# A change to a kernel

A Trainium2 kernel in raw Bass. Each change is traced through the code before it is run; then its result is given, and at the end why.

## The inputs

From the reference program:

~~~python
kernel_name = 'mk_rec_standalone_d1_rec_r8_0d7084'
~~~

The reference program's inputs, by name, type and shape:

~~~text
r_conts: float32 [2048, 13]
r_cates: int32 [2048, 26]
L0_rec_combs: float32 [2048, 741]
L0_rec_emb_table: float32 [12500, 64]
L0_rec_W1: float32 [3237, 1024]
L0_rec_b1: float32 [1024]
L0_rec_ln1_g: float32 [1024]
L0_rec_ln1_b: float32 [1024]
L0_rec_W2: float32 [1024, 1024]
L0_rec_b2: float32 [1024]
L0_rec_ln2_g: float32 [1024]
L0_rec_ln2_b: float32 [1024]
L0_rec_Wout: float32 [1024, 1]
L0_rec_bout: float32 [1]
~~~

## The kernel

This version passes the check below. Parts that the changes do not touch are left out, as marked.

~~~python
from contextlib import ExitStack
import numpy as np
import concourse.bass as bass
from concourse import mybir
F32 = mybir.dt.float32
F32R = mybir.dt.float32r
I32 = mybir.dt.int32
U32 = mybir.dt.uint32
ALU = mybir.AluOpType
ACT = mybir.ActivationFunctionType
P = 128
BATCH = 2048
TILES = BATCH // P
CONT = 13
CATE = 26
FIELDS = CONT + CATE
DIM = 64
VOCAB = 12500
HID = 1024
HALF = HID // 2
EPS = 1e-5
PAIR_ROW0 = FIELDS * DIM
EK = CATE * DIM // P
CC = CONT * CATE
NN = CONT * (CONT - 1) // 2
CONT_AT = CC + NN
FT = 3
PART = CONT_AT + CONT + 1 - FT * P
PART_PAD = 59
PACKED = FT * P + PART_PAD
V_AT = CONT_AT - FT * P
CATE_PAIRS = CATE * (CATE - 1) // 2
NF = 6
FK = 1
KT = EK + NF
K2 = HID // P
W2_AT = 4
W2_EARLY = 3
Y_PART = 2
Y_PARTS = K2 // Y_PART
GROUPS = ((0, 4), (4, 7), (7, 10), (10, 13))
NG = len(GROUPS)
SAMPLES = 4
QUAD = 32
E_ROWS = QUAD - CATE
E_LOW = CONT - E_ROWS
E_COLS = CONT + E_LOW
E_SLOTS = E_COLS // SAMPLES
MOVE = CATE + E_SLOTS
WIDE = MOVE * SAMPLES
STEPS = P // SAMPLES // 2
FILLS = 4
PER_FILL = STEPS // FILLS
V_TILES = (CONT + 1) // 2
V_FIRST = (V_TILES - 1, 0, 1, 2)
V_BEHIND = {9: 3, 10: 4, 11: 5}
TABLE_BEHIND = 6
V_LAST = 5
IN_FLIGHT = 4
PAIR_BREAKS = (4, 8, 13, 18)
COPIES = 4
COPY_ROWS = VOCAB // COPIES
COPY_RUN = 25
STEADY = (0, "own 1", 1, 2, 3, "factor prev", 4, "own 2", "late prev", 13, 14, "own 3", 15, 16, 17, 18, 5,
          "gram 0", 6, "gram 1", 7, "gram 2", 8, "gram 3", 9, 10, "next 0", 11, 12)
FIRST = (0, 1, 2, 3, "own 1", 4, 5, 6, "v 3", "own 2", "v 4", 7, 8, "v 5", "own 3", 9, 10, "gram 0", "gram 1", 11,
         "gram 2", "gram 3", "next 0", 12)
SECOND = (0, 1, 2, 3, "factor prev", "own 1", 13, 14, 4, "late prev", 15, 5, 6, "own 2", 16, 17, 18, 7, "own 3", 8, 9,
          "gram 0", "gram 1", 10, "gram 2", "gram 3", 11, "next 0", 12)
LAST = (0, "own 1", 1, 2, 3, "factor prev", 4, "own 2", "late prev", 13, 14, 15, "own 3", 16, 17, 18, 5,
        "gram 0", "gram 1", 6, "gram 2", 7, "gram 3", 8, 9, 10, 11, "factor", 12)
EMB_WAIT = {a: g + 1 for g, (a, b) in enumerate(GROUPS)}
def cont_at(i):
    return i * (FIELDS - 1) - i * (i - 1) // 2
def cate_at(f):
    return f * (CATE - 1) - f * (f - 1) // 2
def nn_at(i):
    return i * (CONT - 1) - i * (i - 1) // 2
def feature_tiles():
    cate0 = PAIR_ROW0 + CONT_AT
    return [(s, PAIR_ROW0 + P * s) for s in range(FT)] + [(FT + 1, cate0), (FT + 2, cate0 + P)]
def mixed_tile():
    left = CATE_PAIRS - 2 * P
    even, row = left // 16 * 16, PAIR_ROW0 + CONT_AT + 2 * P
    return [(0, CONT_AT - FT * P, PAIR_ROW0 + FT * P), (PART_PAD, even, row),
            (PART_PAD + even, left - even, row + even), (PART, PART_PAD - PART, PAIR_ROW0)]
def feature_rows():
    return np.arange(VOCAB, VOCAB + P, dtype=np.int32).reshape(P, FK)
def build(nc, conts, cates, emb, W1, b1, g1, be1, W2, b2, g2, be2, Wout, bout, rows, out):
    table = nc.dram_tensor("table_scratch", (VOCAB + P, DIM), F32, kind="Internal").ap()
    h1_dram = nc.dram_tensor("h1_scratch", (P, TILES, HID), F32, kind="Internal").ap()
    with ExitStack() as memory:
        def sb(name, shape, dt=F32, ctx=memory):
            return ctx.enter_context(nc.sbuf_tensor(name, shape, dt))
        def sem(name):
            return memory.enter_context(nc.semaphore(name))
        raw = ExitStack()
        raw_hi = [sb(f"raw_hi{k}", [P, HID], F32, raw) for k in range(KT)]
        raw_lo = [sb(f"raw_lo{k}", [P, HID], F32, raw) for k in range(KT)]
        spare = sb("spare", [P, 2 * STEPS * P], F32, raw)
        cc_dots, cc_rows = [sb(name, [P, NF * P], F32, raw)[:, 0:E_COLS * QUAD].rearrange("p (e b) -> p e b", b=QUAD)
                            for name in ("cc_dots", "cc_rows")]
        raw.close()
        w1_hi = sb("w1_hi", [P, KT, HID], F32R)
        w1_lo = sb("w1_lo", [P, KT, HID], F32R)
        g_still = sb("g_still", [P, P, QUAD], F32R)
        f_slots = sb("f_slots", [P, 2, NF, P], F32R)
        g_move = sb("g_move", [P, MOVE, P], F32R)
        x_hl = sb("x_hl", [P, 2, EK, P], F32R)
        xb = sb("xb", [P, CATE * DIM])
        dots = sb("dots", [P, CATE, QUAD])
        chosen = dots[:, :, :].rearrange("p g b -> p (g b)")[:, 0:CATE_PAIRS]
        parts = dots[:, EK:CATE, :].rearrange("p g b -> p (g b)")
        vbd = parts[:, 0:V_TILES * CONT].rearrange("p (n i) -> p n i", i=CONT)
        e_cols = parts[:, 128:128 + E_COLS]
        e_low = parts[:, 160:160 + 4 * SAMPLES]
        feats = sb("feats", [P, PACKED])
        h1_row = sb("h1_row", [P, HID])
        pairs = h1_row[:, 0:CATE * QUAD].rearrange("p (g b) -> p g b", b=QUAD)
        conts_sb = sb("conts_sb", [P, TILES * CONT])
        c1 = sb("c1", [P, CONT])
        idx_all = sb("idx_all", [P, TILES * CATE], U32)
        idx = idx_all[:, 0:2 * CATE].rearrange("p (x f) -> p x f", x=2)
        rows_sb = sb("rows_sb", [P, FK], I32)
        limit = sb("limit", [P, FK])
        last_row = sb("last_row", [P, DIM])
        last_col = sb("last_col", [DIM, 1])
        ee_bc = sb("ee_bc", [P, NN])
        ident = sb("ident", [P, P])
        small = sb("small", [P, 4 * 4])
        bn = small[:, 0:12].rearrange("p (h s) -> p h s", h=2)
        mv = small[:, 12:14]
        bout_bc = small[:, 14:15]
        st = sb("st", [P, 8])
        logit, prob = conts_sb[:, 0:TILES], conts_sb[:, TILES:2 * TILES]
        g1_col = sb("g1_col", [P, K2])
        be1_col = sb("be1_col", [P, K2])
        spare_at = [0]
        def lent(n):
            spare_at[0] += n
            return spare[:, spare_at[0] - n:spare_at[0]]
        cates_sb = lent(TILES * CATE).bitcast(I32)
        cates_f = lent(TILES * CATE)
        shift = lent(TILES * CATE)
        eT = lent(CONT)
        ee = lent(NN)[0:DIM, :]
        ones = lent(P)[0:DIM, :]
        e13 = lent(2 * DIM)[0:CONT, :].rearrange("p (a d) -> p a d", a=2)
        y_hi = w1_hi[:, 0:2, :].rearrange("p a (k b) -> p a k b", k=K2)
        y_lo = w1_lo[:, 0:2, :].rearrange("p a (k b) -> p a k b", k=K2)
        h1 = raw_hi[2:4]
        y = raw_lo[2][:, :].rearrange("p (k b) -> p k b", k=K2)
        h2 = raw_lo[3][:, :]
        w2_hi, w2_lo = w1_hi[:, W2_AT:W2_AT + K2, :], w1_lo[:, W2_AT:W2_AT + K2, :]
        n2 = raw_lo[12:14]
        a2 = raw_lo[14:16]
        r2 = raw_lo[16][:, :]
        b2_bc, g2_bc, be2_bc, wout_bc = [raw_hi[k][:, :] for k in range(12, 16)]
        def pb(name):
            return memory.enter_context(nc.psum_tensor(name, [P, 2, HALF], F32))
        acc = [pb("acc0"), pb("acc1")]
        tr = pb("tr")
        gr = pb("gr")
        cates_in = sem("cates_in")
        conts_in = sem("conts_in")
        e13_in = sem("e13_in")
        rows_in = sem("rows_in")
        last_col_in = sem("last_col_in")
        last_spread = sem("last_spread")
        last_row_done = sem("last_row_done")
        filled = sem("filled")
        table_in = [sem(f"table_in{n}") for n in range(COPIES)]
        last_rows_in = sem("last_rows_in")
        idx_step = sem("idx_step")
        idx_done = sem("idx_done")
        ident_ready = sem("ident_ready")
        w1_in = [sem(f"w1_in{k}") for k in range(KT)]
        v_rows_in = [sem(f"v_rows_in{n}") for n in range(V_TILES)]
        b1_in = sem("b1_in")
        v_in = sem("v_in")
        w1_rounded = sem("w1_rounded")
        w1_split = sem("w1_split")
        v_done = sem("v_done")
        eT_ready = sem("eT_ready")
        setup = sem("setup")
        vbd_ready = sem("vbd_ready")
        ee_ready = sem("ee_ready")
        s_ready = sem("s_ready")
        setup_done = sem("setup_done")
        gathered = [sem(f"gathered{g}") for g in range(NG)]
        trans_ready = sem("trans_ready")
        ts_hi = sem("ts_hi")
        ts_lo = sem("ts_lo")
        conts_done = sem("conts_done")
        cc_turned = sem("cc_turned")
        cc_whole = sem("cc_whole")
        feat_done = sem("feat_done")
        f_trans = sem("f_trans")
        f_hi = sem("f_hi")
        f_lo = sem("f_lo")
        gram_ready = sem("gram_ready")
        xg_hi = sem("xg_hi")
        xg_lo = sem("xg_lo")
# ... lines 204 to 241 left out
        LN_STEPS = 8
        def at(x):
            return slice(x, x + 1) if isinstance(x, int) else bass.ds(x, 1)
        block = memory.enter_context(nc.Block())
        def stands_alone(eng):
            eng.sem_inc(passed, 1)
        def last_psum():
            return gr[:, 0, 0:DIM]
        def t_bank(g):
            return (tr[:, 0, :], gr[:, 1, :])[g % 2]
        def gram_part(q, s):
            banks = (gr, tr)[q % 2][QUAD * s:QUAD * (s + 1), :, 0:PER_FILL * WIDE]
            return banks.rearrange("p u (c g s) -> p s u c g", c=PER_FILL, s=SAMPLES)[:, s, :, :, 0:CATE]
        def cc_part(q, half):
            at = slice(half * P // 2, (half + 1) * P // 2)
            banks = (gr, tr)[q % 2][at, :, 0:PER_FILL * WIDE].rearrange("p u (c w) -> p u c w", c=PER_FILL)
            to = cc_dots[at, :, :].rearrange("p e (u j) -> p u j e", u=2)
            return to[:, :, PER_FILL * q:PER_FILL * (q + 1), :], banks[:, :, :, SAMPLES * CATE:WIDE]
        def dots_part(q, s):
            to = dots[QUAD * s:QUAD * (s + 1), :, :].rearrange("p g (u j) -> p u j g", u=2)
            return to[:, :, PER_FILL * q:PER_FILL * (q + 1), :]
        def still_to(h, a, b, of):
            return g_still[DIM * h:DIM * (h + 1), :, of + 2 * a:2 * b:2].rearrange("p (j s) f -> p s j f", s=SAMPLES)
        def still_from(a, b, of):
            return x_hl[DIM * of:DIM * (of + 1), 0, a:b, :].rearrange("p k (s j) -> p s j k", s=SAMPLES)
        def still_psum(g, of):
            a, b = GROUPS[g]
            bank = t_bank(g)[DIM * of:DIM * (of + 1), 0:(b - a) * P]
            return bank.rearrange("p (k s j) -> p s j k", k=b - a, s=SAMPLES)
        def move_part(n, of, to):
            a, b = GROUPS[n]
            return (g_move[DIM * to:DIM * (to + 1), of + 2 * a:2 * b:2, :],
                    x_hl[DIM * of:DIM * (of + 1), 0, a:b, :])
        def late_view(h):
            return f_slots[:, h, FT:NF, :].rearrange("p k b -> p (k b)")
        def late_psum():
            return gr[:, 0, 0:3 * P]
        def factor_view(h):
            return f_slots[:, h, 0:FT, :].rearrange("p k b -> p (k b)")
        def factor_psum():
            return tr[:, 1, 0:FT * P]
        def tail_view(h):
            return f_slots[0:PART_PAD, h, FT, :]
        def tail_psum():
            return gr[0:PART_PAD, 0, 3 * P:4 * P]
        def sums2(par):
            return acc[par]
        def load_h1(eng, x, par):
            if not isinstance(x, int) or x >= 2:
                eng.wait_ge(t2_ready, x - 1)
                stands_alone(eng)
            eng.dma_start(h1[par][:, :], h1_dram[:, at(x), :].rearrange("p o n -> p (o n)")).then_inc(h1_in[par], 16)
        def v_rows(n):
            m = min(P, CONT * DIM - n * P)
            return raw_hi[EK + n][0:m, :] if n < NF else h1_row[0:m, :]
        @block.sync
        def _(sp):
            with nc.allow_non_contiguous_dma(reason="a row to the partitions"):
                sp.dma_start(last_col[:, :], emb[VOCAB - 1:VOCAB, :].rearrange("o d -> d o")).then_inc(last_col_in, 16)
            sp.dma_start(e13[:, 0, :], emb[0:CONT, :]).then_inc(e13_in, 16)
            def v_load(n):
                return v_rows(n), W1[n * P:n * P + v_rows(n).shape[0], :], v_rows_in[n]
            def table_copy(n):
                part = slice(n * COPY_ROWS, (n + 1) * COPY_ROWS)
                runs = [t[part, :].rearrange("(a r) d -> a (r d)", r=COPY_RUN) for t in (table, emb)]
                return runs[0], runs[1], table_in[n]
            loads = [v_load(n) for n in V_FIRST]
# ... lines 309 to 317 left out
            for n, (to, of, landed) in enumerate(loads):
# ... lines 319 to 322 left out
                if n == 2 * IN_FLIGHT:
                    sp.wait_ge(last_row_done, 1)
                    sp.dma_start(table[VOCAB:VOCAB + P, :], last_row[:, :]).then_inc(last_rows_in, 16)
                if n >= IN_FLIGHT:
                    sp.wait_ge(loads[n - IN_FLIGHT][2], 16)
# ... lines 328 to 358 left out
            sp.wait_ge(out_done, 16)
        @block.gpsimd
        def _(pool):
            nc.gpsimd.memset(ident[:, :], 0.0).then_inc(ident_ready, 1)
            pool.wait_ge(ident_ready, 1)
            nc.gpsimd.affine_select(out=ident[:, :], in_=ident[:, :], compare_op=ALU.not_equal, fill=1.0,
                                    base=0, pattern=[[-1, P]], channel_multiplier=1).then_inc(ident_ready, 1)
            def progress(x, f):
                if f == 7:
                    pool.wait_ge(f_trans, x - 1)
                    stands_alone(pool)
                elif f == 10:
                    pool.wait_ge(l_trans, x - 1)
                    stands_alone(pool)
                elif f == 14:
                    pool.wait_ge(trans_ready, NG * x)
                    stands_alone(pool)
                elif f in (21, 23, 25):
                    pool.wait_ge(gram_ready, FILLS * (x - 1) + (f - 19) // 2)
                    stands_alone(pool)
            def table_whole():
                for n in range(COPIES):
                    pool.wait_ge(table_in[n], 16)
                pool.wait_ge(last_rows_in, 16)
            def gather(x, par, first=False, tied=False):
                pool.wait_ge(idx_done, x + 1)
                stands_alone(pool)
                for g, (a, b) in enumerate(GROUPS):
                    bounded = first and g < NG - 1
                    if bounded:
                        pool.wait_ge(filled, g + 1)
                    elif first:
                        pool.wait_ge(idx_done, 2)
                        table_whole()
                    else:
                        pool.wait_ge(trans_ready, NG * (x - 1) + g + 1)
                        stands_alone(pool)
                    for f in range(2 * a, 2 * b):
                        if tied:
                            progress(x, f)
                        to = xb[:, f * DIM:(f + 1) * DIM]
                        at_row = bass.IndirectOffsetOnAxis(ap=idx[:, par, f:f + 1], axis=0)
                        if bounded:
                            done = nc.gpsimd.indirect_dma_start(out=to, out_offset=None, in_=emb, in_offset=at_row,
                                                                bounds_check=VOCAB - 1, oob_is_err=False)
                        else:
                            done = nc.gpsimd.indirect_dma_start(out=to, out_offset=None, in_=table, in_offset=at_row)
                        done.then_inc(gathered[g], 16)
            gather(0, 0, first=True)
            gather(1, 1)
            with pool.Fori(0, (TILES - 2) // 2) as i:
                for u in range(2):
                    gather(2 * i + (2 + u), u, tied=True)
            def affine2(x, par):
                pool.wait_ge(n2_ready, x + 1)
                if not isinstance(x, int) or x >= 2:
                    pool.wait_ge(logit_done, x - 1)
                nc.gpsimd.tensor_tensor(a2[par][:, :], n2[par][:, :], g2_bc, ALU.mult).then_inc(a2_mul, 1)
                pool.wait_ge(a2_mul, x + 1)
                nc.gpsimd.tensor_tensor(a2[par][:, :], a2[par][:, :], be2_bc, ALU.add).then_inc(a2_ready, 1)
            pool.wait_ge(par_in, 16 * 4)
            for x in range(2):
                affine2(x, x)
            with pool.Fori(0, (TILES - 4) // 2) as i:
                for u in range(2):
                    affine2(2 * i + (2 + u), u)
        @block.tensor
        def _(pe):
            def three(o, a, b, w, v, first, last):
                nc.tensor.matmul(o, a, w, start=first, stop=False)
                nc.tensor.matmul(o, a, v, start=False, stop=False)
                return nc.tensor.matmul(o, b, w, start=False, stop=last)
            def stationary(h, kt):
                return x_hl[:, h, kt, :] if kt < EK else f_slots[:, h, kt - EK, :]
            def half_k_tile(par, kt, h):
                return three(acc[par][:, h, :], stationary(0, kt), stationary(1, kt),
                             w1_hi[:, kt, h * HALF:(h + 1) * HALF],
                             w1_lo[:, kt, h * HALF:(h + 1) * HALF], kt == 0, kt == KT - 1)
            def transpose_group(x, g, first=False):
                a, b = GROUPS[g]
                n = 16 * 2 * (b - a)
                pe.wait_ge(gathered[g], n * x + n)
                if g >= 2:
                    pe.wait_ge(xg_lo, NG * x + g - 1)
                elif not first:
                    all_taken(x - 1)
                for kt in range(a, b):
                    last = nc.tensor.transpose(t_bank(g)[:, (kt - a) * P:(kt - a + 1) * P],
                                               xb[:, kt * P:(kt + 1) * P], ident[:, :])
                last.then_inc(trans_ready, 1)
            def all_taken(x):
                pe.wait_ge(taken_act, FILLS * x + FILLS)
                pe.wait_ge(taken_dve, FILLS * x + FILLS)
            def factor(x):
                pe.wait_ge(feat_done, x + 1)
                all_taken(x)
                for t in range(FT):
                    last = nc.tensor.transpose(tr[:, 1, t * P:(t + 1) * P], feats[:, t * P:(t + 1) * P], ident[:, :])
                last.then_inc(f_trans, 1)
            def late(x):
                pe.wait_ge(chosen_done, x + 1)
                for n, a in enumerate((CATE_PAIRS - P, 0, P)):
                    nc.tensor.transpose(gr[:, 0, n * P:(n + 1) * P], chosen[:, a:a + P], ident[:, :])
                nc.tensor.transpose(gr[0:PART_PAD, 0, 3 * P:4 * P], feats[:, FT * P:PACKED],
                                    ident[:, :]).then_inc(l_trans, 1)
            def gram(x, q, first=False):
                if q >= 2:
                    pe.wait_ge(taken_act, FILLS * x + q - 1)
                    pe.wait_ge(taken_dve, FILLS * x + q - 1)
                elif q == 1:
                    if not first:
# ... lines 470 to 490 left out
            def v_product(n):
                pe.wait_ge(v_rows_in[n], 16)
                rows_n = v_rows(n)
                for h in range(2):
                    done = nc.tensor.matmul(acc[1][0:CONT, h, :], vbd[0:rows_n.shape[0], n, :],
                                            rows_n[:, h * HALF:(h + 1) * HALF],
                                            start=n == V_FIRST[0], stop=n == V_LAST)
                if n == V_LAST:
                    done.then_inc(v_done, 1)
            v_product(V_FIRST[0])
            pe.wait_ge(ee_ready, 1)
            nc.tensor.matmul(tr[:, 1, 0:NN], ones, ee, start=True, stop=True).then_inc(s_ready, 1)
            for n in V_FIRST[1:]:
                v_product(n)
            pe.wait_ge(setup_done, 1)
            transpose_group(0, 0, first=True)
            def share(x, what, first, last):
                if what == "own 1":
                    transpose_group(x, 1, first)
                elif what == "own 2":
                    transpose_group(x, 2)
                elif what == "own 3":
                    transpose_group(x, 3)
                elif what in ("v 3", "v 4", "v 5"):
                    v_product(int(what[-1]))
                elif what in ("gram 0", "gram 1", "gram 2", "gram 3"):
                    gram(x, int(what[-1]), first)
                elif what == "factor":
                    factor(x)
                elif what == "next 0" and not last:
                    transpose_group(x + 1, 0)
                elif what == "factor prev":
                    factor(x - 1)
                elif what == "late prev":
                    late(x - 1)
            def k_tile(x, par, kt):
                if kt in EMB_WAIT:
                    pe.wait_ge(ts_lo, NG * x + EMB_WAIT[kt])
                if kt == EK:
                    pe.wait_ge(f_lo, x + 1)
                if kt == EK + FT:
                    pe.wait_ge(tail_lo, x + 1)
                for h in range(2):
                    done = half_k_tile(par, kt, h)
                if kt == KT - 1:
                    done.then_inc(acc_ready, 1)
                return done
            def iteration(x, par, order=STEADY, first=False, last=False):
                if not isinstance(x, int) or x >= 2:
                    pe.wait_ge(norm_act, x - 1)
                    pe.wait_ge(norm_dve, x - 1)
                elif x == 1:
                    pe.wait_ge(v_in, 1)
                for what in order:
                    if isinstance(what, str):
                        share(x, what, first, last)
                    elif what < EK:
                        if first:
                            pe.wait_ge(w1_split, what + 1)
                        done = k_tile(x, par, what)
                        if last:
                            done.then_inc(w1_free, 1)
                    else:
                        if isinstance(x, int) and x == 1:
                            pe.wait_ge(w1_split, what + 1)
                        k_tile(x - 1, 1 - par, what)
                if last:
                    for kt in range(EK, KT):
                        if kt == EK + 2:
                            late(x)
                            transpose2(0, 0)
                        done = k_tile(x, par, kt)
                        if kt < KT - 1:
                            done.then_inc(w1_free, 1)
                    product2(0, 0, first=True)
            def transpose2(x, par):
                t = tr if par == 0 else gr
                if isinstance(x, int) and x < 2:
                    pe.wait_ge(*((f_lo, TILES), (tail_lo, TILES))[par])
                pe.wait_ge(h1_in[par], 8 * x + 16 - 8 * par)
                if not isinstance(x, int) or x >= 2:
                    pe.wait_ge(y_ready, K2 * (x - 1))
                for k in range(K2):
                    last = nc.tensor.transpose(t[:, k // 4, (k % 4) * P:(k % 4 + 1) * P],
                                               h1[par][:, k * P:(k + 1) * P], ident[:, :])
                last.then_inc(t2_ready, 1)
# ... lines 577 to 606 left out
            iteration(0, 0, FIRST, first=True)
            iteration(1, 1, SECOND)
            iteration(2, 0)
            with pe.Fori(0, (TILES - 4) // 2) as i:
# ... lines 611 to 622 left out
        def _(act):
            def h1_store(x):
                act.wait_ge(norm_act, x + 1)
                act.wait_ge(norm_dve, x + 1)
                stands_alone(act)
                act.dma_start(h1_dram[:, at(x), :].rearrange("p o n -> p (o n)"), h1_row[:, :]).then_inc(h1_out, 16)
            act.dma_start(cates_sb, cates.rearrange("(p x) f -> p (x f)", x=TILES)).then_inc(cates_in, 16)
            act.dma_start(e13[:, 1, :], emb[0:CONT, :]).then_inc(e13_in, 16)
            def split_group(x, g):
                a, b = GROUPS[g]
                n = (b - a) * P
                act.wait_ge(trans_ready, NG * x + g + 1)
                nc.scalar.copy(x_hl[:, 0, a:b, :].rearrange("p k b -> p (k b)"), t_bank(g)[:, 0:n]).then_inc(ts_hi, 1)
            def still_copies(x, n):
                a, b = GROUPS[n]
                act.wait_ge(ts_hi, NG * x + n + 1)
                for of in range(2):
                    nc.scalar.copy(still_to(0, a, b, of), still_from(a, b, of))
            def move_copies(x, n, which=(0, 1, 2, 3)):
                for m in which:
                    to, x_hi = move_part(n, m // 2, m % 2)
                    last = nc.scalar.mul(to, x_hi, 2.0) if m % 2 else nc.scalar.copy(to, x_hi)
                if which[-1] == 3:
                    last.then_inc(xg_hi, 1)
            def gram_copies(x, n):
                still_copies(x, n)
                move_copies(x, n)
            def factor_hi(x):
                act.wait_ge(f_trans, x + 1)
                nc.scalar.copy(factor_view(0), factor_psum()).then_inc(f_hi, 1)
            def late_features_hi(x):
                act.wait_ge(l_trans, x + 1)
                nc.scalar.copy(late_view(0), late_psum()).then_inc(late_hi, 1)
            def tail_features_hi(x):
                act.wait_ge(late_lo, x + 1)
                nc.scalar.copy(tail_view(0), tail_psum()).then_inc(tail_hi, 1)
            def take_dots(x, q, first=False):
                act.wait_ge(gram_ready, FILLS * x + q + 1)
                if q == 0 and not first:
                    act.wait_ge(l_trans, x)
                for s in range(2):
                    nc.scalar.mul(dots_part(q, s), gram_part(q, s), 0.5)
                nc.scalar.copy(*cc_part(q, 0)).then_inc(taken_act, 1)
            def root(x):
                act.wait_ge(ln, LN_STEPS * x + 3)
                nc.scalar.activation(st[:, 1:2], st[:, 0:1], ACT.Sqrt).then_inc(sqrt_done, 1)
            def norm1(x, par, rooted=False):
                if not rooted:
                    root(x)
                act.wait_ge(ln, LN_STEPS * x + 8)
                act.wait_ge(chosen_done, x + 1)
                if not isinstance(x, int) or x >= 1:
                    act.wait_ge(h1_out, 16 * x)
                nc.scalar.activation(h1_row[:, 0:HALF], acc[par][:, 0, :], ACT.Identity,
                                     bias=st[:, 7:8], scale=st[:, 6:7]).then_inc(norm_act, 1)
            def w1_hi_part(k):
                act.wait_ge(w1_in[k], 16 * (len(mixed_tile()) if k == EK + FT else 1))
                if k == EK + FT:
                    act.wait_ge(b1_in, 16)
                    act.wait_ge(v_in, 1)
                nc.scalar.copy(w1_hi[:, k, :], raw_lo[k][:, :]).then_inc(w1_rounded, 1)
            def w1_hi_parts(*ks):
                for k in ks:
                    w1_hi_part(k)
            def fill(g):
                a, b = GROUPS[g]
                to = xb[:, 2 * a * DIM:2 * b * DIM].rearrange("p (f d) -> p f d", d=DIM)
                nc.scalar.copy(to, last_psum().unsqueeze(1).to_broadcast([P, 2 * (b - a), DIM])).then_inc(filled, 1)
            act.wait_ge(last_spread, 1)
            for g in range(NG - 1):
                fill(g)
            nc.scalar.copy(last_row[:, :], last_psum()).then_inc(last_row_done, 1)
            w1_hi_parts(0, 1, 2, 3, 4, 5)
            split_group(0, 0)
            w1_hi_part(6)
            act.wait_ge(setup_done, 1)
            gram_copies(0, 0)
            split_group(0, 1)
            gram_copies(0, 1)
            w1_hi_parts(7, 8)
            def copy_v():
                act.wait_ge(v_done, 1)
                nc.scalar.copy(raw_lo[EK + FT][V_AT:V_AT + CONT, :],
                               acc[1][0:CONT, :, :].rearrange("p h n -> p (h n)")).then_inc(v_in, 1)
            def w2_hi_part(k):
                act.wait_ge(w2_in[k], 16)
                nc.scalar.copy(w2_hi[:, k, :], raw_lo[W2_AT + k][:, :]).then_inc(w2_hi_done, 1)
            def last_features(x):
                factor_hi(x)
                act.wait_ge(w1_free, W2_AT)
                for k in range(W2_EARLY):
                    w2_hi_part(k)
                late_features_hi(x)
                tail_features_hi(x)
            def first_tile():
                split_group(0, 2)
                gram_copies(0, 2)
                w1_hi_parts(9, 10, 11, 12)
                split_group(0, 3)
                gram_copies(0, 3)
                copy_v()
                for q in range(FILLS):
                    take_dots(0, q, first=True)
                split_group(1, 0)
                w1_hi_parts(13, 14, 15, 16, 17, 18)
                factor_hi(0)
                split_group(1, 1)
                still_copies(1, 0)
                move_copies(1, 0, (0, 1))
                late_features_hi(0)
                move_copies(1, 0, (2, 3))
                tail_features_hi(0)
            def second_tile():
                gram_copies(1, 1)
                split_group(1, 2)
                gram_copies(1, 2)
                split_group(1, 3)
                gram_copies(1, 3)
                root(0)
                take_dots(1, 0)
                norm1(0, 0, rooted=True)
                h1_store(0)
                for q in range(1, FILLS):
                    take_dots(1, q)
                split_group(2, 0)
            def iteration(x, par, last=False):
                gram_copies(x, 0)
                split_group(x, 1)
                gram_copies(x, 1)
                factor_hi(x - 1)
                split_group(x, 2)
                late_features_hi(x - 1)
                still_copies(x, 2)
                tail_features_hi(x - 1)
                move_copies(x, 2, (0, 1))
                split_group(x, 3)
                move_copies(x, 2, (2, 3))
                gram_copies(x, 3)
                root(x - 1)
                take_dots(x, 0)
                norm1(x - 1, 1 - par, rooted=True)
                h1_store(x - 1)
                for q in range(1, FILLS):
                    take_dots(x, q)
                if last:
                    last_features(x)
                else:
                    split_group(x + 1, 0)
            first_tile()
            second_tile()
            iteration(2, 0)
            with act.Fori(0, (TILES - 4) // 2) as i:
                for u in range(2):
                    iteration(2 * i + (3 + u), 1 - u)
            iteration(TILES - 1, 1, last=True)
            def relu1(x, par):
                t = tr if par == 0 else gr
                act.wait_ge(t2_ready, x + 1)
# ... lines 781 to 790 left out
            def y_round(x, par, n):
                part = slice(Y_PART * n, Y_PART * (n + 1))
                act.wait_ge(y_ready, K2 * x + Y_PART * (n + 1))
                nc.scalar.copy(y_hi[:, par, part, :], y[:, part, :]).then_inc(y_hi_done, 1)
            def norm2(x, par):
                root(x + TILES)
                act.wait_ge(ln, LN_STEPS * x + (LN_STEPS * TILES + 8))
                if not isinstance(x, int) or x >= 2:
                    act.wait_ge(a2_mul, x - 1)
                nc.scalar.activation(n2[par][:, :], h2, ACT.Identity,
                                     bias=st[:, 7:8], scale=st[:, 6:7]).then_inc(n2_ready, 1)
            act.wait_ge(w1_free, 4)
            act.wait_ge(g1_in, 48)
# ... lines 804 to 806 left out
            relu1(1, 1)
            norm1(TILES - 1, 1)
            h1_store(TILES - 1)
            act.wait_ge(acc_ready, TILES)
# ... lines 811 to 823 left out
        def _(dve):
            TT = nc.vector.tensor_tensor
            TS = nc.vector.tensor_scalar
            STT = nc.vector.scalar_tensor_tensor
            done = [0]
            def step(ins):
                done[0] += 1
                ins.then_inc(setup, 1)
            def spread(view, at, *dims):
                return bass.AP(view.tensor, view.offset + at, [view.ap[0], *[list(d) for d in dims]])
            def indices(x, par):
                dve.wait_ge(idx_step, 5)
                nc.vector.tensor_copy(idx[:, par, :].unsqueeze(1),
                                      idx_all[:, :].rearrange("p (x f) -> p x f", f=CATE)[:, at(x), :]
                                      ).then_inc(idx_done, 1)
            step(nc.vector.memset(parts[:, 128:192], 0.0))
            step(nc.vector.memset(vbd[:, :, :], 0.0))
            step(nc.vector.memset(ones, 1.0))
            step(nc.vector.memset(feats[:, CONT_AT + CONT:CONT_AT + CONT + 1], 1.0))
            step(nc.vector.memset(feats[:, CONT_AT + CONT + 1:PACKED], 0.0))
            def wrapped(n, a, b, to):
                x, s = cates_sb[:, a:b], shift[:, a:b]
                TS(s, x, 0.0, float(VOCAB), ALU.is_lt, ALU.mult).then_inc(idx_step, 1)
                dve.wait_ge(idx_step, n + 1)
                return STT(to, x, -float(VOCAB), s, ALU.max, ALU.add)
# ... lines 849 to 852 left out
            step(nc.vector.tensor_copy(eT, tr[:, 0, 0:CONT]))
            dve.wait_ge(setup, done[0])
            vflat = vbd[:, :, :].rearrange("p n i -> p (n i)")
            hop = CONT + 2
            nc.vector.tensor_copy(vflat[0:DIM, 0::hop], eT[0:DIM, 0::2])
            nc.vector.tensor_copy(vflat[DIM:P, 1::hop], eT[DIM:P, 1::2]).then_inc(vbd_ready, 1)
            for i in range(CONT - 1):
                last = TS(ee[:, nn_at(i):nn_at(i + 1)], eT[0:DIM, i + 1:CONT], eT[0:DIM, i:i + 1], None, ALU.mult)
            last.then_inc(ee_ready, 1)
            nc.vector.tensor_copy(e_cols[0:DIM, 0:CONT], eT[0:DIM, :])
            step(nc.vector.tensor_copy(e_cols[DIM:P, 0:CONT], eT[DIM:P, :]))
            def constant_columns(k):
                to = g_move[:, CATE + k, :].rearrange("p (s j) -> p s j", s=SAMPLES)
                of = e_cols[:, SAMPLES * k:SAMPLES * (k + 1)]
                return nc.vector.tensor_copy(to, of.unsqueeze(2).to_broadcast([P, SAMPLES, P // SAMPLES]))
            dve.wait_ge(setup, done[0])
            for k in range(3):
                constant_columns(k)
            step(constant_columns(3))
            dve.wait_ge(setup, done[0])
            step(TT(e_low[0:DIM, :].rearrange("p (k s) -> p k s", s=SAMPLES),
                    e_cols[0:DIM, 0:4 * SAMPLES].rearrange("p (k s) -> p k s", s=SAMPLES),
                    g_move[0:DIM, CATE:CATE + 4, 0:P:P // SAMPLES].bitcast(F32), ALU.subtract))
            dve.wait_ge(setup, done[0])
            step(nc.vector.tensor_copy(e_cols[0:DIM, CONT:E_COLS], e_low[0:DIM, 0:E_LOW]))
            dve.wait_ge(setup, done[0])
            constant_columns(3)
            step(constant_columns(4))
# ... lines 881 to 884 left out
            dve.wait_ge(idx_step, 4)
            TS(idx_all[:, rest].bitcast(I32), cates_f[:, rest], limit[:, 0:1], None, ALU.min).then_inc(idx_step, 1)
            dve.wait_ge(idx_step, 5)
            dve.sem_inc(idx_done, 1)
            dve.wait_ge(s_ready, 1)
            dve.wait_ge(setup, done[0])
            nc.vector.tensor_copy(ee_bc[:, :], tr[:, 1, 0:NN])
            TS(g_still[0:DIM, :, CATE:QUAD], e_low[0:DIM, E_LOW:CONT].unsqueeze(1).to_broadcast([DIM, P, E_ROWS]),
               2.0, None, ALU.mult)
            nc.vector.memset(g_still[DIM:P, :, CATE:QUAD].bitcast(F32), 0.0).then_inc(setup_done, 1)
            def split_group(x, g):
                a, b = GROUPS[g]
                n = (b - a) * P
                dve.wait_ge(ts_hi, NG * x + g + 1)
                TT(x_hl[:, 1, a:b, :].rearrange("p k b -> p (k b)"), t_bank(g)[:, 0:n],
                   x_hl[:, 0, a:b, :].rearrange("p k b -> p (k b)").bitcast(F32), ALU.subtract).then_inc(ts_lo, 1)
            def still_low(x, g):
                a, b = GROUPS[g]
                dve.wait_ge(ts_hi, NG * x + g + 1)
                for of in range(2):
                    last = TT(still_to(1, a, b, of), still_psum(g, of), still_from(a, b, of).bitcast(F32), ALU.subtract)
                last.then_inc(xg_lo, 1)
            def w1_lo_part(k):
                dve.wait_ge(w1_rounded, k + 1)
                if k >= 1:
                    dve.wait_ge(w1_split, k)
                TT(w1_lo[:, k, :], raw_lo[k][:, :], w1_hi[:, k, :].bitcast(F32),
                   ALU.subtract).then_inc(w1_split, 1)
            def cont_features(x, first=False):
# ... lines 914 to 918 left out
                row = conts_sb[:, :].rearrange("p (x f) -> p x f", f=CONT)[:, at(x), :]
                nc.vector.tensor_copy(feats[:, CONT_AT:CONT_AT + CONT].unsqueeze(1), row)
                nc.vector.tensor_copy(c1[:, :].unsqueeze(1), row).then_inc(conts_done, 1)
                dve.wait_ge(conts_done, x + 1)
                for i in range(CONT - 1):
                    STT(feats[:, cont_at(i):cont_at(i) + CONT - 1 - i], ee_bc[:, nn_at(i):nn_at(i + 1)],
                        c1[:, i:i + 1], c1[:, i + 1:CONT], ALU.mult, ALU.mult)
            def turn_dots(x):
                dve.wait_ge(taken_act, FILLS * x + FILLS)
                dve.wait_ge(taken_dve, FILLS * x + FILLS)
                if not isinstance(x, int) or x >= 1:
                    dve.wait_ge(h1_out, 16 * x)
                nc.vector.transpose(pairs[:, :, :], dots[:, :, :]).then_inc(pairs_done, 1)
                nc.vector.transpose(cc_rows[:, :, :], cc_dots[:, :, :]).then_inc(cc_turned, 1)
            def cate_features(x):
# ... lines 934 to 936 left out
                TT(cc_rows[:, E_LOW:CONT, 0:CATE], cc_rows[:, E_LOW:CONT, 0:CATE],
                   pairs[:, :, CATE:QUAD].rearrange("p f i -> p i f"), ALU.add).then_inc(cc_whole, 1)
                dve.wait_ge(cc_whole, x + 1)
                for i in range(0, CONT, 2):
                    n = min(2, CONT - i)
                    at0 = cont_at(i) + CONT - 1 - i
                    to = spread(feats[:, :], at0, (FIELDS - 2 - i, n), (1, CATE))
                    last = TT(to, cc_rows[:, i:i + n, 0:CATE], c1[:, i:i + n].unsqueeze(2).to_broadcast([P, n, CATE]),
                              ALU.mult)
                last.then_inc(feat_done, 1)
            def factor_lo(x):
                dve.wait_ge(f_hi, x + 1)
                TT(factor_view(1), factor_psum(), factor_view(0).bitcast(F32),
                   ALU.subtract).then_inc(f_lo, 1)
            def late_features_lo(x):
                dve.wait_ge(late_hi, x + 1)
                TT(late_view(1), late_psum(), late_view(0).bitcast(F32),
                   ALU.subtract).then_inc(late_lo, 1)
            def tail_features_lo(x):
                dve.wait_ge(tail_hi, x + 1)
                TT(tail_view(1), tail_psum(), tail_view(0).bitcast(F32), ALU.subtract).then_inc(tail_lo, 1)
            def take_dots(x, q, first=False):
                dve.wait_ge(gram_ready, FILLS * x + q + 1)
                if q == 0 and not first:
                    dve.wait_ge(l_trans, x)
                for s in range(2, SAMPLES):
                    TS(dots_part(q, s), gram_part(q, s), 0.5, None, ALU.mult)
                nc.vector.tensor_copy(*cc_part(q, 1)).then_inc(taken_dve, 1)
            def cate_pairs(x, amid=None):
                dve.wait_ge(pairs_done, x + 1)
                S = pairs[:, :, :]
                for f in range(CATE - 1):
                    if f in PAIR_BREAKS:
                        last.then_inc(pair_parts, 1)
                        dve.wait_ge(pair_parts, len(PAIR_BREAKS) * x + PAIR_BREAKS.index(f) + 1)
                        stands_alone(dve)
                        if f == PAIR_BREAKS[1] and amid is not None:
                            amid()
                    last = TT(chosen[:, cate_at(f):cate_at(f + 1)], S[:, f, f + 1:CATE], S[:, f + 1:CATE, f], ALU.add)
                last.then_inc(chosen_done, 1)
            def layer_norm(x, rows, used, between=None, after_mean=None, behind_root=None):
                b = LN_STEPS * x
                for h in range(2):
                    if between is not None:
                        between(h)
                    last = nc.vector.bn_stats(bn[:, h, :], rows[:, h, :])
# ... lines 983 to 986 left out
                dve.wait_ge(ln, b + 2)
                TS(st[:, 0:1], mv[:, 1:2], EPS, None, ALU.add).then_inc(ln, 1)
                if after_mean is not None:
                    after_mean()
                if behind_root is not None:
                    behind_root()
                dve.wait_ge(sqrt_done, x + 1)
                nc.vector.reciprocal(st[:, 2:3], st[:, 1:2]).then_inc(ln, 1)
                dve.wait_ge(ln, b + 4)
                STT(st[:, 3:4], st[:, 2:3], st[:, 2:3], st[:, 0:1], ALU.mult, ALU.mult).then_inc(ln, 1)
                dve.wait_ge(ln, b + 5)
                TS(st[:, 4:5], st[:, 3:4], -0.5, 1.5, ALU.mult, ALU.add).then_inc(ln, 1)
                dve.wait_ge(ln, b + 6)
                if used is not None:
                    dve.wait_ge(*used)
                TT(st[:, 6:7], st[:, 2:3], st[:, 4:5], ALU.mult).then_inc(ln, 1)
                dve.wait_ge(ln, b + 7)
                if after_mean is not None:
                    return
                STT(st[:, 7:8], mv[:, 0:1], -1.0, st[:, 6:7], ALU.mult, ALU.mult).then_inc(ln, 1)
            def norm1(x, par, behind_root=None):
                dve.wait_ge(acc_ready, x + 1)
                first = isinstance(x, int) and x == 0
                layer_norm(x, acc[par], None if first else (norm_act, x), behind_root=behind_root)
                dve.wait_ge(chosen_done, x + 1)
                if not first:
                    dve.wait_ge(h1_out, 16 * x)
                TS(h1_row[:, HALF:HID], acc[par][:, 1, :], mv[:, 0:1], st[:, 6:7],
                   ALU.subtract, ALU.mult).then_inc(norm_dve, 1)
            def w1_lo_parts(*ks):
                for k in ks:
                    w1_lo_part(k)
            w1_lo_parts(0, 1, 2, 3, 4, 5)
            split_group(0, 0)
            w1_lo_part(6)
            still_low(0, 0)
            cont_features(0, first=True)
            split_group(0, 1)
            still_low(0, 1)
            w1_lo_parts(7, 8)
            def w2_lo_part(k):
                dve.wait_ge(w2_hi_done, k + 1)
                TT(w2_lo[:, k, :], raw_lo[W2_AT + k][:, :], w2_hi[:, k, :].bitcast(F32),
                   ALU.subtract).then_inc(w2_done, 1)
            def last_features(x):
                turn_dots(x)
                cate_features(x)
                factor_lo(x)
                cate_pairs(x)
                w2_lo_part(0)
                late_features_lo(x)
                tail_features_lo(x)
                w2_lo_part(1)
            def first_tile():
                split_group(0, 2)
                still_low(0, 2)
                w1_lo_parts(9, 10, 11, 12)
                split_group(0, 3)
                still_low(0, 3)
                indices(2, 0)
                for q in range(FILLS):
                    take_dots(0, q, first=True)
                split_group(1, 0)
                turn_dots(0)
                cate_features(0)
                w1_lo_parts(13, 14)
                factor_lo(0)
                split_group(1, 1)
                cate_pairs(0)
                w1_lo_parts(15, 16)
                late_features_lo(0)
                tail_features_lo(0)
                still_low(1, 0)
            def second_tile():
                w1_lo_parts(17, 18)
                split_group(1, 2)
                still_low(1, 1)
                still_low(1, 2)
                cont_features(1)
                split_group(1, 3)
                still_low(1, 3)
                indices(3, 1)
                norm1(0, 0, lambda: take_dots(1, 0))
                for q in range(1, FILLS):
                    take_dots(1, q)
                turn_dots(1)
                split_group(2, 0)
            def iteration(x, par, last=False):
                cate_features(x - 1)
                still_low(x, 0)
                cate_pairs(x - 1, lambda: split_group(x, 1))
                still_low(x, 1)
                factor_lo(x - 1)
                split_group(x, 2)
                late_features_lo(x - 1)
                still_low(x, 2)
                tail_features_lo(x - 1)
                split_group(x, 3)
                still_low(x, 3)
                cont_features(x)
                if not isinstance(x, int) or x < TILES - 2:
                    indices(x + 2, par)
                norm1(x - 1, 1 - par, lambda: take_dots(x, 0))
                for q in range(1, FILLS):
                    take_dots(x, q)
                if last:
                    last_features(x)
                else:
                    turn_dots(x)
                    split_group(x + 1, 0)
            first_tile()
            second_tile()
            iteration(2, 0)
            with dve.Fori(0, (TILES - 6) // 2) as i:
                for u in range(2):
                    iteration(2 * i + (3 + u), 1 - u)
            iteration(TILES - 3, 1)
            iteration(TILES - 2, 0)
            iteration(TILES - 1, 1, last=True)
            def split_y(x, par):
                for n in range(Y_PARTS):
                    part = slice(Y_PART * n, Y_PART * (n + 1))
                    dve.wait_ge(y_hi_done, Y_PARTS * x + n + 1)
                    TT(y_lo[:, par, part, :], y[:, part, :], y_hi[:, par, part, :].bitcast(F32),
                       ALU.subtract).then_inc(y_split, 1)
            def add_b2(x, par):
                dve.wait_ge(acc2_ready, x + 1)
                if not isinstance(x, int) or x >= 1:
                    dve.wait_ge(n2_ready, x)
                TT(h2.rearrange("p (h n) -> p h n", h=2), sums2(par)[:, :, :],
                   b2_bc.rearrange("p (h n) -> p h n", h=2), ALU.add).then_inc(h2_done, 1)
            def norm2(x):
                dve.wait_ge(h2_done, x + 1)
                layer_norm(x + TILES, h2.rearrange("p (h n) -> p h n", h=2), None)
            def last_sums(x, par):
                def half(h):
                    if h == 0:
                        dve.wait_ge(first_half, 1)
                    else:
                        dve.wait_ge(acc2_ready, x + 1)
                    TT(h2[:, h * HALF:(h + 1) * HALF], sums2(par)[:, h, :], b2_bc[:, h * HALF:(h + 1) * HALF],
                       ALU.add).then_inc(half_sum, 1)
                    dve.wait_ge(half_sum, h + 1)
                dve.wait_ge(a2_mul, x)
                layer_norm(x + TILES, h2.rearrange("p (h n) -> p h n", h=2), None, half, lambda: centred(x, par))
            def centred(x, par):
                STT(a2[par][:, :], h2, mv[:, 0:1], g2_bc, ALU.subtract, ALU.mult).then_inc(a2_mul, 1)
            def affine2_whole(x, par, first=True):
                dve.wait_ge(a2_ready, x)
                if first:
                    centred(x, par)
                dve.wait_ge(a2_mul, x + 1)
                STT(a2[par][:, :], a2[par][:, :], st[:, 6:7], be2_bc, ALU.mult, ALU.add).then_inc(a2_ready, 1)
            def product_out(x, par):
                dve.wait_ge(a2_ready, x + 1)
                if not isinstance(x, int) or x >= 1:
                    dve.wait_ge(logit_done, x)
                STT(r2, a2[par][:, :], 0.0, wout_bc, ALU.max, ALU.mult,
                    accum_out=logit[:, at(x)]).then_inc(logit_done, 1)
            split_y(0, 0)
            for k in range(2, K2):
                w2_lo_part(k)
            norm1(TILES - 1, 1)
            dve.wait_ge(acc_ready, TILES)
            split_y(1, 1)
# ... lines 1152 to 1173 left out
_INS = ["r_conts", "r_cates", "L0_rec_emb_table", "L0_rec_W1", "L0_rec_b1", "L0_rec_ln1_g", "L0_rec_ln1_b",
        "L0_rec_W2", "L0_rec_b2", "L0_rec_ln2_g", "L0_rec_ln2_b", "L0_rec_Wout", "L0_rec_bout"]
def kernel(**inputs):
# ... lines 1177 to 1180 left out
    for name in _INS:
        a = np.ascontiguousarray(inputs[name])
        arrays[f"in_{name}"] = a
        args.append(nc.dram_tensor(f"in_{name}", a.shape, mybir.dt.from_np(a.dtype), kind="ExternalInput").ap())
    arrays["feature_rows"] = feature_rows()
    args.append(nc.dram_tensor("feature_rows", (P, FK), I32, kind="ExternalInput").ap())
    args.append(nc.dram_tensor("out", (BATCH, 1), F32, kind="ExternalOutput").ap())
# ... lines 1188 to 1191 left out
~~~

## The check

Each version is built for the chip and then run in the instruction-level simulator with its race detector on. The run must end, and the outputs must be finite and agree with the reference within bounds. A version can fail by a data race, a semaphore race, a deadlock, NaN or inf, wrong values, a read of memory that it has not written, or a refusal by the build. The simulator fills memory that was never written with NaN and refuses most reads of bytes that still belong to an earlier tile.

## Change 1, to the kernel above

~~~diff
--- before.py
+++ after.py
@@ -65,7 +65,7 @@
           "gram 0", 6, "gram 1", 7, "gram 2", 8, "gram 3", 9, 10, "next 0", 11, 12)
 FIRST = (0, 1, 2, 3, "own 1", 4, 5, 6, "v 3", "own 2", "v 4", 7, 8, "v 5", "own 3", 9, 10, "gram 0", "gram 1", 11,
          "gram 2", "gram 3", "next 0", 12)
-SECOND = (0, 1, 2, 3, "factor prev", "own 1", 13, 14, 4, "late prev", 15, 5, 6, "own 2", 16, 17, 18, 7, "own 3", 8, 9,
+SECOND = (0, 1, 2, "factor prev", "own 1", 3, 13, 14, 4, "late prev", 15, 5, 6, "own 2", 16, 17, 18, 7, "own 3", 8, 9,
           "gram 0", "gram 1", 10, "gram 2", "gram 3", 11, "next 0", 12)
 LAST = (0, "own 1", 1, 2, 3, "factor prev", 4, "own 2", "late prev", 13, 14, 15, "own 3", 16, 17, 18, 5,
         "gram 0", "gram 1", 6, "gram 2", 7, "gram 3", 8, 9, 10, 11, "factor", 12)
@@ -125,6 +125,7 @@
         limit = sb("limit", [P, FK])
         last_row = sb("last_row", [P, DIM])
         last_col = sb("last_col", [DIM, 1])
+        zero_idx = sb("zero_idx", [QUAD, 1], U32)
         ee_bc = sb("ee_bc", [P, NN])
         ident = sb("ident", [P, P])
         small = sb("small", [P, 4 * 4])
@@ -165,6 +166,8 @@
         conts_in = sem("conts_in")
         e13_in = sem("e13_in")
         rows_in = sem("rows_in")
+        zeros = sem("zeros")
+        zero_rows_in = sem("zero_rows_in")
         last_col_in = sem("last_col_in")
         last_spread = sem("last_spread")
         last_row_done = sem("last_row_done")
@@ -404,6 +407,13 @@
                         else:
                             done = nc.gpsimd.indirect_dma_start(out=to, out_offset=None, in_=table, in_offset=at_row)
                         done.then_inc(gathered[g], 16)
+            def first_rows():
+                nc.gpsimd.memset(zero_idx[:, :], 0).then_inc(zeros, 1)
+                pool.wait_ge(zeros, 1)
+                nc.gpsimd.indirect_dma_start(
+                    out=last_row[0:QUAD, :], out_offset=None, in_=emb,
+                    in_offset=bass.IndirectOffsetOnAxis(ap=zero_idx[:, 0:1], axis=0)).then_inc(zero_rows_in, 16)
+            first_rows()
             gather(0, 0, first=True)
             gather(1, 1)
             with pool.Fori(0, (TILES - 2) // 2) as i:
@@ -688,9 +698,12 @@
                 a, b = GROUPS[g]
                 to = xb[:, 2 * a * DIM:2 * b * DIM].rearrange("p (f d) -> p f d", d=DIM)
                 nc.scalar.copy(to, last_psum().unsqueeze(1).to_broadcast([P, 2 * (b - a), DIM])).then_inc(filled, 1)
+            act.wait_ge(setup, 3)
+            nc.scalar.activation(st[0:DIM, 1:2], ones[:, 0:1], ACT.Sqrt)
             act.wait_ge(last_spread, 1)
             for g in range(NG - 1):
                 fill(g)
+            act.wait_ge(zero_rows_in, 16)
             nc.scalar.copy(last_row[:, :], last_psum()).then_inc(last_row_done, 1)
             w1_hi_parts(0, 1, 2, 3, 4, 5)
             split_group(0, 0)
@@ -740,9 +753,10 @@
                 gram_copies(1, 3)
                 root(0)
                 take_dots(1, 0)
+                take_dots(1, 1)
                 norm1(0, 0, rooted=True)
                 h1_store(0)
-                for q in range(1, FILLS):
+                for q in range(2, FILLS):
                     take_dots(1, q)
                 split_group(2, 0)
             def iteration(x, par, last=False):
@@ -1040,9 +1054,10 @@
             def first_tile():
                 split_group(0, 2)
                 still_low(0, 2)
-                w1_lo_parts(9, 10, 11, 12)
+                w1_lo_parts(9, 10)
                 split_group(0, 3)
                 still_low(0, 3)
+                w1_lo_parts(11, 12)
                 indices(2, 0)
                 for q in range(FILLS):
                     take_dots(0, q, first=True)
@@ -1066,8 +1081,11 @@
                 split_group(1, 3)
                 still_low(1, 3)
                 indices(3, 1)
-                norm1(0, 0, lambda: take_dots(1, 0))
-                for q in range(1, FILLS):
+                def first_takes():
+                    take_dots(1, 0)
+                    take_dots(1, 1)
+                norm1(0, 0, first_takes)
+                for q in range(2, FILLS):
                     take_dots(1, q)
                 turn_dots(1)
                 split_group(2, 0)
~~~

### Trace

1. The diff, in its order.
- `SECOND`: K-tile 3 moves behind `"factor prev"` and `"own 1"` in PE's second tile.
- `zero_idx`: a new [32, 1] U32 SBUF tensor of 4 bytes per partition.
- `zeros` and `zero_rows_in`: two new semaphores.
- `first_rows()` on Pool: a memset of `zero_idx`, a wait, then an indirect DMA from `emb` into `last_row[0:QUAD]`.
- ACT start: a wait on `setup` of 3, then a Sqrt that reads `ones[:, 0:1]` and writes `st[0:DIM, 1:2]`.
- ACT: a wait on `zero_rows_in` of 16 before the copy into `last_row`.
- ACT and DVE, second tile: `take_dots(1, 1)` moves before the rest of norm1; the loops then start at 2.
- DVE, first tile: `w1_lo_parts(11, 12)` moves behind `split_group(0, 3)` and `still_low(0, 3)`.

2. `SECOND`. K-tile 3 of tile 1 reads `x_hl[:, :, 3, :]` and the W1 slot 3. It has no entry in `EMB_WAIT` (keys 0, 4, 7, 10), and K-tile 0 has already waited `ts_lo` of 5 on PE. Can the moved transposes let something overwrite its operands? `transpose_group(1, 1)` writes `gr[:, 1, :]` and releases writes to `x_hl[:, :, 4:7]`, last read by tile 0 earlier on PE. `factor(0)` writes `tr[:, 1, :]` and releases `f_slots[..., 0:3]`. Slot 3 of x is rewritten only after `"next 0"`, which stays behind. Neither share waits for K-tile 3: `factor(0)` needs `feat_done` of 1 and `all_taken(0)`, and `own 1` needs the gather and `all_taken(0)`. No fault here.

3. Pool's `first_rows`. The memset increments `zeros`, and `pool.wait_ge(zeros, 1)` precedes the DMA that reads the indices. The DMA writes 32 rows of `last_row` from row 0 of `emb`. Its bytes are overwritten by ACT's copy of `last_psum()`, and `act.wait_ge(zero_rows_in, 16)` stands before that copy. The DMA semaphore at 16 means that all data landed, so the two writes are ordered. SP stores `last_row` only after `last_row_done`. This closes.

4. DVE's W1 order. `w1_lo_part(11)` still waits `w1_rounded` of 12 and `w1_split` of 11, after part 10. PE's `FIRST` issues `"own 3"`, then 9 and 10, and K-tile 10 waits `ts_lo` of 4 and `w1_split` of 11. DVE can give both before 11: part 10 comes before `split_group(0, 3)`, which waits ACT's fourth `ts_hi`, which waits `trans_ready` of 4 from `"own 3"`. `"own 3"` needs `xg_lo` of 2 from `still_low(0, 1)`, already issued. K-tile 11 follows gram 0 and gram 1 on PE. The body of `gram` is partly left out; the printed q >= 2 waits concern takes. No cycle appears.

5. The early `take_dots(1, 1)`. DVE issues it as `behind_root`, before `wait_ge(sqrt_done, 1)`; ACT issues `root(0)` before either take. Both takes wait `gram_ready` of 5 and 6. PE reaches gram 0 and gram 1 in `SECOND` after 16, 17, 18, which raise `acc_ready`, and after `"own 3"`; none of these waits on norm1 of tile 0. Gram 2 then waits each taken semaphore at 5, already counted. The takes keep the order 0, 1, 2, 3 on both engines. No deadlock and no count changes.

6. The Sqrt's source: who writes `ones` first? DVE's first three steps are the memset of `parts`, of `vbd` and of `ones`, each adding 1 to `setup`; ACT's wait for 3 therefore covers the memset. The value is 1.0, so the result is finite. The destination `st[0:DIM, 1:2]` is rewritten by ACT's `root(0)` before DVE reads it behind `sqrt_done`. That side closes.

7. Who overwrites `ones` afterwards? `ones` is lent from `spare`, which is opened in the `raw` stack and closed before `w1_hi`, `w1_lo` and `g_still` are allocated. Sizes: 19 raw_hi tensors of 4096 bytes make 77824 bytes, equal to `w1_hi`; raw_lo equals `w1_lo` likewise; `spare` has 2 * 16 * 128 = 4096 words, equal to `g_still` with 128 * 32. So `g_still` occupies the bytes of `spare`.

8. The offset of `ones`: cates_sb, cates_f and shift take 3 * 416 = 1248 words, eT 13 gives 1261, ee 78 gives 1339. `ones[:, 0:1]` is word 1339 on partitions 0 to 63. As a `g_still` index, 1339 = 41 * 32 + 27, slot 41, column 27. DVE's setup ends with `TS(g_still[0:DIM, :, CATE:QUAD], ...)`, columns 26 to 31 on partitions 0 to 63. That write covers the very word that the Sqrt reads.

9. Does anything order ACT's read before that DVE write? The printed DVE waits before it are `setup` and `idx_step` (DVE's own counts) and `s_ready`. `s_ready` comes from PE's matmul of `ones` and `ee`, behind `v_product(6)`, whose rows are SP's first load, and behind `ee_ready` from DVE. SP waits for ACT's `last_row_done` only at load index 8, so the first load does not pass through it. The matmul's own read of `ones` is what `s_ready` protects; the new second reader has no such signal.

10. ACT's own signals: the Sqrt has no `then_inc`. Later ACT increments are `filled` (taken by Pool), `last_row_done` (taken by SP) and `w1_rounded`, which DVE first waits on in `w1_lo_parts`, after `setup_done`. ACT's two DMAs are issued before the Sqrt, so `cates_in` and `e13_in` say nothing about it. The Trainium skill's overview states that engines run in parallel and synchronize only through semaphores, so elapsed time orders nothing. A few DVE lines and PE lines of the setup are left out and could hold a wait on ACT, but no printed ACT increment exists between the Sqrt and them except `filled` and `last_row_done`, whose printed users are Pool and SP.

11. Weighing: the schedule changes and the row fetch close. The Sqrt's read of `ones[:, 0:1]` against DVE's write into `g_still` is a read-then-write pair on one word across two engines with no semaphore path. Even if the read is early enough in time to give correct numbers, the detector should report the unordered pair. The forecast is a data race found during setup, before any output is formed.

Verdict before the run: it fails with a data race (chance of passing: 14 in 100).

### Result

The version failed with a data race.

~~~text
RaceCondition: Single-core race (core 0)
WRITE(g_still) without proper synchronization with prior op READ(spare) which is Activation instruction #3, but this WRITE is only synchronized with Activation instructions through #0.
Prior Instruction I-2492 : ACT Activation wait:S[setup]>=3 out=[dt.float32@st_set+1:[[8, 64], [1, 1]]] in=[dt.float32@spare_set+1339:[[4096, 64], [1, 1]], 0, 1, 0] func=ActivationFunctionType.Sqrt 
Current Instruction I-3293 : DVE TensorScalarPtr out=[dt.float32r@g_still_set+26:[[4096, 64], [32, 128], [1, 6]]] in=[dt.float32@dots_set+583:[[832, 64], [0, 128], [1, 6]], 2] op0=AluOpType.mult reverse0=False op1=AluOpType.bypass reverse1=False apply_transpose=False is_tensor_scalar_addr=False is_scalar_tensor_tensor=False is_tensor_tensor_scan=False negate_second_output=False 
~~~

## Trying a fix

Steps 7 to 10 found this fault: the Sqrt reads `spare` word 1339, and DVE's `TS` on `g_still` (start 26, step 32) writes it, synchronized with Activation only through #0. A source in storage of its own, such as the constant column of `feats`, removes the pair.

~~~diff
--- before.py
+++ after.py
@@ -699,6 +699,6 @@
                 to = xb[:, 2 * a * DIM:2 * b * DIM].rearrange("p (f d) -> p f d", d=DIM)
                 nc.scalar.copy(to, last_psum().unsqueeze(1).to_broadcast([P, 2 * (b - a), DIM])).then_inc(filled, 1)
-            act.wait_ge(setup, 3)
-            nc.scalar.activation(st[0:DIM, 1:2], ones[:, 0:1], ACT.Sqrt)
+            act.wait_ge(setup, 4)
+            nc.scalar.activation(st[0:DIM, 1:2], feats[0:DIM, CONT_AT + CONT:CONT_AT + CONT + 1], ACT.Sqrt)
             act.wait_ge(last_spread, 1)
             for g in range(NG - 1):
~~~

DVE's fourth setup step writes 1.0 into this column, and a wait for 4 covers it. The printed feature writes stop before the column, and `feats` is allocated outside the `raw` stack, so no later write should meet the read. The wait depends only on DVE's opening memsets and adds no cycle. A fault in the row fetch or in the earlier takes could still have been hidden, and some setup lines are left out, but a pass is likely. Chance of passing: 88 in 100.

The patched version passed the check.

The run confirms that no unordered pair remains in the simulator; the patched version was not run on a chip. The patch cures the fault for the check: the Sqrt's source now has bytes of its own. It gives up only a start after the third memset, now the fourth. Another place is a `then_inc` on the Sqrt with a DVE wait before the `TS` on `g_still`. The row fetch and the moved shares were not tested alone.

## Why change 1 failed

The deciding rule is that a write into reused bytes must be ordered after every read of their old contents; for a read on another engine the order must come from semaphores, directly or through a chain of waits. The message shows it, and the Trainium skill's overview supports it: engines synchronize only through semaphores. Before the change, `s_ready` protected `ones`, whose reader was PE's matmul.

By the printed code a chip's output would not be harmed (not run). Whatever the Sqrt reads, its result is dropped: `root(0)` rewrites `st[:, 1:2]` on the same in-order engine before DVE's reciprocal, behind `sqrt_done`.

On a chip. Only the checker objects to this; by the code and the pages no harm to the result on a chip follows (not run).

The trace in hindsight. The forecast was right. Steps 7 to 10 decided it.

Step 8 has one false phrase: "DVE's setup ends with `TS(g_still[0:DIM, :, CATE:QUAD], ...)`". The last instruction there is the memset of `g_still[DIM:P, :, CATE:QUAD]`, which carries `setup_done`. The finding is untouched.

Step 10 left room for a hidden wait in left-out DVE or PE lines; the result settles that none ordered the pair. Its last sentence names only `filled` and `last_row_done`, but ACT also raises `w1_rounded` after the Sqrt and before its own wait on `setup_done`; the printed DVE wait on it comes after the write, so the finding stands. Step 4 leaned on a partly left-out `gram`. The patched version keeps the other hunks and passed, so together they held in the simulator, though none was tested alone.

To carry over. When an added instruction on another engine reads a buffer lent from overlaid memory, find the next writer of those bytes under the other name and the semaphore, or chain of waits, that orders it after this read. A signal from an existing reader does not cover the new one unless that signal is itself ordered after the new read.
